# A change to a kernel

A Trainium2 kernel in raw Bass. Each change is traced through the code before it is run; then its result is given, and at the end why.

## The inputs

From the reference program:

~~~python
kernel_name = 'mk_sandwich_d1_jaxref_r2_a587f1'
~~~

The reference program's inputs, by name, type and shape:

~~~text
L0_attn_x: float32 [2, 8192, 512]
L0_attn_W_alpha_w: float32 [512, 512]
L0_attn_W_alpha_b: float32 [512]
L0_attn_W_B_w: float32 [512, 512]
L0_attn_W_B_b: float32 [512]
L0_attn_W_C_w: float32 [512, 512]
L0_attn_W_C_b: float32 [512]
L0_attn_D_param: float32 [512]
L0_attn_ln_w: float32 [512]
L0_attn_ln_b: float32 [512]
L0_ffn_weight: float32 [512, 512]
~~~

## The kernel

This version passes the check below. Parts that the changes do not touch are left out, as marked.

~~~python
from contextlib import ExitStack
import numpy as np
import concourse.bass as bass
from concourse import mybir
ALU = mybir.AluOpType
ACT = mybir.ActivationFunctionType
F32 = mybir.dt.float32
F16 = mybir.dt.float16
AX_X = mybir.AxisListType.X
RMAX = bass.bass_isa.ReduceOp.max
P = 128
EPS = 1e-5
ROUND = 1.5 * 2.0 ** 23
TINY = 1e-30
W_TOP = 2.0 ** 14
N_SCALE = 2.0 ** 11
Z_SCALE = 2.0 ** 10
H_TOP = 2.0 ** 15
LAG_N = 1
LAG_T1 = 2
LAG_AU = 5
LAG_SPLIT = 6
LAG_Y = 9
LAG_Z = 10
LAG_Q = 11
LAG_F = 12
ROUND_BEATS = 16
def gated_scan_ternary_block(nc, x, Wa, ba, WB, bB, WC, bC, D, lw, lb, FW, ident, signs, out):
    B, T, DM = x.shape
    C = DM // P
    G = 4
    TILES = B * T // P
    GT = G * P
    assert B == 2 and C == 4 and DM == 512 and T % (2 * GT) == 0 and C == G
    assert TILES % ROUND_BEATS == 0
    SQ = float(np.sqrt(DM))
    HAD = float(np.float32(1.0 / np.sqrt(DM)))
    XS, DXS, OS, SS = ROUND_BEATS, 8, 4, 16
    with ExitStack() as ctx:
        def sb(name, shape, dt=F32):
            return ctx.enter_context(nc.sbuf_tensor(name, shape, dt))
        def bank(name):
            return ctx.enter_context(nc.psum_tensor(name, [P, DM], F32))
        def sem(name):
            return ctx.enter_context(nc.semaphore(name))
        WaT = sb("WaT", [P, 2, C, DM], F16)
        WBT = sb("WBT", [P, 2, C, DM], F16)
        WCT = sb("WCT", [P, 2, C, DM], F16)
        ternT = sb("ternT", [P, C, DM], F16)
        bias_rows = sb("bias_rows", [P, DM], F16)
        bias_pick = sb("bias_pick", [P, P], F16)
        S128 = sb("S128", [P, P], F16)
        I128 = sb("I128", [P, P])
        I16 = sb("I16", [P, P], F16)
        ones = sb("ones", [P, P])
        Dbc = sb("Dbc", [P, DM])
        swbc = sb("swbc", [P, DM])
        pw = sb("pw", [P, 4])
        xt = sb("xt", [P, XS, DM])
        dx = sb("dx", [P, DXS, DM])
        n1 = sb("n1", [P, 2, DM])
# ... lines 62 to 94 left out
        r1 = sb("r1", [P, SS, 1])
        gr = sb("gr", [P, SS, 1])
# ... lines 97 to 101 left out
        Wa_raw, WB_raw = hf[:, 0, :, :], hf[:, 1, :, :]
        WC_raw = dx[:, 0:C, :]
        FW_raw = dx[:, C:2 * C, :]
        WC_s = xt[:, XS - C:XS, :]
        lwb = ob[:, 0, :]
        lbb = ob[:, 1, :]
        bCb = ob[:, 2, :]
        bCh = sb("bCh", [P, DM], F16)
# ... lines 110 to 114 left out
        wc_m, bc_m, top, gtop, ginv, Gp = [one[:, n:n + 1] for n in range(6)]
        TA, TB, AL, UU, YY, XH, FF, TS = [bank(n) for n in ("TA", "TB", "AL", "UU", "YY", "XH", "FF", "TS")]
        TQ = TS[:, 0:DM // 2].bitcast(F16)
        x_loaded = [sem(f"x_loaded{n}") for n in range(XS)]
        stored = [sem(f"stored{n}") for n in range(OS)]
        (wa_loaded, wb_loaded, wc_loaded, fw_loaded, memset_done,
         prep_v, w_scaled, w_turned, w_hi, w_lo, squares_done, norms_done, top_done, wc_hi,
         bnx_done, aggx_done, tx_done, powx_done, nbx_done, r1_done, er_done, n1_done,
# ... lines 123 to 127 left out
         powf_done, nbf_done, fin_done, final_done) = [sem(n) for n in (
            "wa_loaded", "wb_loaded", "wc_loaded", "fw_loaded", "memset_done",
            "prep_v", "w_scaled", "w_turned", "w_hi", "w_lo", "squares_done", "norms_done", "top_done", "wc_hi",
            "bnx_done", "aggx_done", "tx_done", "powx_done", "nbx_done", "r1_done", "er_done", "n1_done",
# ... lines 132 to 137 left out
        def wait(eng, s, count):
            if not isinstance(count, int) or count > 0:
                eng.wait_ge(s, count)
        def live(k0, tile):
            return not isinstance(k0, int) or 0 <= k0 + tile < TILES
        def beats(eng, beat, last=LAG_F + 1):
            for s in range(ROUND_BEATS):
                beat(0, s)
            with eng.Fori(ROUND_BEATS, TILES - ROUND_BEATS + 1, ROUND_BEATS) as k0:
                for s in range(ROUND_BEATS):
                    beat(k0, s)
            for s in range(last):
                beat(TILES, s)
        def rows(k0, n):
            half = n // (2 * G)
            return (n // G) % 2, k0 * (P // 2) + half * GT + (n % G) * P
        block = ctx.enter_context(nc.Block())
        ready = {}
        @block.vector
        def _(dve):
            count = [0]
            def step(ins):
                count[0] += 1
                ins.then_inc(prep_v, 1)
                dve.wait_ge(prep_v, count[0])
            dve.wait_ge(wa_loaded, 6 * 16)
            for W_raw, loaded, badd, b_in, b_out, rm, wi, sa, name, first in (
                    (Wa_raw, None, baw, ba_c, bap, rmA, wiA, saA, "A", 0),
                    (WB_raw, wb_loaded, bBw, bB_c, bBp, rmB, wiB, saB, "B", C)):
                if loaded is not None:
                    dve.wait_ge(loaded, 16)
                for j in range(C):
                    step(nc.vector.scalar_tensor_tensor(out=junk, in0=W_raw[:, j, :], scalar=1.0, in1=lbb,
                                                        op0=ALU.mult, op1=ALU.mult, accum_out=badd[:, j:j + 1]))
                step(nc.vector.tensor_tensor(b_out, badd, b_in, ALU.add))
                step(nc.vector.tensor_tensor(W_raw, W_raw, lwb.unsqueeze(1).broadcast_to([P, C, DM]), ALU.mult))
                step(nc.vector.tensor_reduce(rm, W_raw, AX_X, ALU.max, apply_absolute_value=True))
# ... lines 175 to 179 left out
                ready["s" + name] = count[0]
                if name == "B":
                    step(nc.vector.tensor_scalar(ab, bBp, -1.0, None, ALU.mult))
                    step(nc.vector.tensor_tensor(ab, ab, bBp, ALU.max))
                    dve.wait_ge(norms_done, 1)
                    step(nc.vector.scalar_tensor_tensor(out=sig, in0=nrm, scalar=SQ * 1.001, in1=ab,
                                                        op0=ALU.mult, op1=ALU.add))
                    step(nc.vector.tensor_scalar(sig, sig, T / H_TOP, TINY, ALU.mult, ALU.max))
                    ready["sig"] = count[0]
                    step(nc.vector.reciprocal(isig, sig))
                    step(nc.vector.tensor_tensor(su, saB, isig, ALU.mult))
                    step(nc.vector.tensor_tensor(bu, bBp, isig, ALU.mult))
                    ready["su"] = count[0]
                WT = WaT if name == "A" else WBT
                for j in range(C):
                    bk = (TS, TB)[j % 2]
                    dve.wait_ge(w_hi, first + j + 1)
                    nc.vector.tensor_tensor(WT[:, 1, :, j * P:(j + 1) * P], bk[:, :].rearrange("p (c n) -> p c n", c=C),
                                            WT[:, 0, :, j * P:(j + 1) * P], ALU.subtract).then_inc(w_lo, 1)
            dve.wait_ge(wc_loaded, 3 * 16)
            step(nc.vector.tensor_reduce(bc_m, bCb, AX_X, ALU.max, apply_absolute_value=True))
            dve.wait_ge(w_hi, 3 * C)
            step(nc.vector.tensor_reduce(wc_m, WC_s.rearrange("p c d -> p (c d)"), AX_X, ALU.max,
                                         apply_absolute_value=True))
            step(nc.vector.tensor_tensor(top, wc_m, bc_m, ALU.max))
            ready["top"] = count[0]
            dve.wait_ge(top_done, 1)
            step(nc.vector.tensor_scalar(gtop, gtop, TINY, None, ALU.max))
            step(nc.vector.reciprocal(ginv, gtop))
            step(nc.vector.tensor_scalar(ginv, ginv, W_TOP, None, ALU.mult))
            step(nc.vector.tensor_scalar(Gp, gtop, 1.0 / W_TOP, None, ALU.mult))
            ready["ginv"] = count[0]
            dve.wait_ge(wc_hi, 2)
            step(nc.vector.scalar_tensor_tensor(out=WCT[:, 1, :, :].rearrange("p c d -> p (c d)"),
                                                in0=WC_s.rearrange("p c d -> p (c d)"), scalar=ginv,
                                                in1=WCT[:, 0, :, :].rearrange("p c d -> p (c d)"),
                                                op0=ALU.mult, op1=ALU.subtract))
            step(nc.vector.tensor_copy(bias_rows[0:64, :], bCh[0:64, :]))
            step(nc.vector.scalar_tensor_tensor(out=bias_rows[64:P, :], in0=bCb[64:P, :], scalar=ginv[64:P, :],
                                                in1=bCh[64:P, :], op0=ALU.mult, op1=ALU.subtract))
            ready["WC"] = count[0]
            dve.wait_ge(fw_loaded, 2 * 16)
            step(nc.vector.tensor_reduce(asum, FW_raw, AX_X, ALU.add, apply_absolute_value=True))
            step(nc.vector.tensor_scalar(sc, asum, 1.0 / DM, 1e-5, ALU.mult, ALU.max))
            step(nc.vector.tensor_scalar(hp, sc, 0.5, None, ALU.mult))
            step(nc.vector.tensor_scalar(hn, sc, -0.5, None, ALU.mult))
            step(nc.vector.tensor_scalar(swc, sc, HAD / Z_SCALE, None, ALU.mult))
            for j in range(C):
# ... lines 228 to 231 left out
            for j in range(C):
                step(nc.vector.tensor_scalar(swbc[:, j * P:(j + 1) * P], I128[:, :], swc[:, j:j + 1], None, ALU.mult))
            ready["diag"] = count[0]
            def beat(k0, s):
# ... lines 236 to 273 left out
                if live(k0, f):
                    wait(dve, F_done, k0 + f + 1)
                    wait(dve, fin_done, k0 + f - 1)
                    nc.vector.scalar_tensor_tensor(out=fb[:, f % 2, :], in0=FF[:, :], scalar=qs[:, sf, :],
                                                   in1=swbc[:, :], op0=ALU.mult, op1=ALU.mult).then_inc(fev_done, 1)
                if live(k0, m):
                    wait(dve, aggx_done, k0 + m + 1)
                    nc.vector.tensor_scalar(ve_x[:, sm, 0:1], mv_x[:, sm, 1:2], 1.0 + EPS, EPS * EPS,
                                            ALU.mult, ALU.add)
# ... lines 283 to 289 left out
                if live(k0, y):
                    wait(dve, Y_done, k0 + y + 1)
                    wait(dve, dx_done, k0 + y + 1)
                    wait(dve, er_done, k0 + y + 1)
# ... lines 294 to 317 left out
                if live(k0, m):
                    wait(dve, r1_done, k0 + m + 1)
                    nc.vector.tensor_tensor(gr[:, sm, :], r1[:, sm, :], Gp, ALU.mult)
                    nc.vector.scalar_tensor_tensor(out=er[:, sm, :], in0=r1[:, sm, :], scalar=EPS, in1=r1[:, sm, :],
# ... lines 322 to 355 left out
                if live(k0, y):
                    wait(dve, aggz_done, k0 + y + 1)
                    nc.vector.tensor_scalar(ve_z[:, sy, :], mv_z[:, sy, 1:2], EPS, None, ALU.add).then_inc(tz_done, 1)
            beats(dve, beat)
        @block.tensor
        def _(pe):
            pe.wait_ge(wa_loaded, 6 * 16)
            for turn in range(4 * C):
                bk, j = (TS, TB)[turn % 2], turn % C
                W_raw, columns = ((Wa_raw, True), (WB_raw, True), (WC_raw, False), (FW_raw, True))[turn // C]
                if turn < 2 * C:
                    pe.wait_ge(w_scaled, turn + 1)
                elif turn == 2 * C:
                    pe.wait_ge(wc_loaded, 3 * 16)
                elif turn >= 3 * C:
                    pe.wait_ge(prep_v, ready["tern", j])
                if turn >= 2:
                    pe.wait_ge(w_lo if turn - 2 < 2 * C else w_hi, turn - 1)
                for c in range(C):
                    src = W_raw[:, j, c * P:(c + 1) * P] if columns else W_raw[:, c, j * P:(j + 1) * P]
                    last = nc.tensor.transpose(bk[:, c * P:(c + 1) * P], src, I128[:, :])
                last.then_inc(w_turned, 1)
            pe.wait_ge(prep_v, ready["diag"])
            pe.wait_ge(memset_done, 6)
            pe.wait_ge(w_hi, 4 * C - 1)
            for j in range(C):
                last = nc.tensor.matmul(TS[:, j * P:(j + 1) * P], ones[:, :], swbc[:, j * P:(j + 1) * P],
                                        start=True, stop=True)
            last.then_inc(w_turned, 1)
            def project(bk, WT, a, i_par, done):
                for p, (wh, nh) in enumerate(((0, 0), (1, 0), (0, 1))):
                    for c in range(C):
                        last = nc.tensor.matmul(bk[:, :], WT[:, wh, c, (a % G) * P:(a % G + 1) * P],
                                                nT[:, i_par, nh, c, :], start=p == 0 and c == 0,
                                                stop=p == 2 and c == C - 1)
                last.then_inc(done, 1)
            def beat(k0, s):
# ... lines 393 to 420 left out
                if live(k0, n):
                    wait(pe, q16_done, k0 + n + 1)
                    wait(pe, qT_done, k0 + n)
                    for c in range(C):
                        last = nc.tensor.transpose(TQ[:, c * P:(c + 1) * P], q16[:, n % 2, c * P:(c + 1) * P], I16[:, :])
# ... lines 426 to 442 left out
                if live(k0, n):
                    wait(pe, lo2_done, k0 + n + 1)
                    wait(pe, q_done, k0 + n)
                    for c in range(C):
                        for hl in range(2):
                            last = nc.tensor.matmul(XH[:, c * P:(c + 1) * P], zT[:, n % 2, hl, c * P:(c + 1) * P],
                                                    S128[:, :], start=hl == 0, stop=hl == 1)
                    last.then_inc(XH_done, 1)
            pe.wait_ge(w_hi, 4 * C + 2)
            pe.wait_ge(prep_v, ready["diag"])
            beats(pe, beat)
        @block.scalar
        def _(act):
            act.wait_ge(wa_loaded, 6 * 16)
            for W_raw, WT, wi, name, first in ((Wa_raw, WaT, wiA, "A", 0), (WB_raw, WBT, wiB, "B", C)):
                act.wait_ge(prep_v, ready[name])
                for j in range(C):
                    if name == "B":
                        nc.scalar.activation(n1[:, 0, :], W_raw[:, j, :], ACT.Square,
                                             accum_out=ssq[:, j:j + 1]).then_inc(squares_done, 1)
                        act.wait_ge(squares_done, j + 1)
                    nc.scalar.activation(W_raw[:, j, :], W_raw[:, j, :], ACT.Copy,
                                         scale=wi[:, j:j + 1]).then_inc(w_scaled, 1)
                for j in range(C):
                    act.wait_ge(w_turned, first + j + 1)
                    nc.scalar.activation(WT[:, 0, :, j * P:(j + 1) * P],
                                         (TS, TB)[j % 2][:, :].rearrange("p (c n) -> p c n", c=C),
                                         ACT.Copy).then_inc(w_hi, 1)
            act.wait_ge(prep_v, ready["sig"])
            for j in range(C):
                act.wait_ge(w_turned, 2 * C + j + 1)
                nc.scalar.activation(WC_s[:, j, :], (TS, TB)[j % 2][:, :], ACT.Copy,
                                     scale=sig[:, j:j + 1]).then_inc(w_hi, 1)
            act.wait_ge(prep_v, ready["ginv"])
            nc.scalar.activation(WCT[:, 0, :, :].rearrange("p c d -> p (c d)"), WC_s.rearrange("p c d -> p (c d)"),
                                 ACT.Copy, scale=ginv).then_inc(wc_hi, 1)
            nc.scalar.activation(bCh[:, :], bCb, ACT.Copy, scale=ginv).then_inc(wc_hi, 1)
            for j in range(C):
                act.wait_ge(w_turned, 3 * C + j + 1)
                nc.scalar.activation(ternT[:, :, j * P:(j + 1) * P],
                                     (TS, TB)[j % 2][:, :].rearrange("p (c n) -> p c n", c=C),
                                     ACT.Copy).then_inc(w_hi, 1)
            act.wait_ge(w_turned, 4 * C + 1)
            nc.scalar.activation(swbc[:, :], TS[:, :], ACT.Copy).then_inc(w_hi, 1)
            nc.scalar.activation(I16[:, :], I128[:, :], ACT.Copy).then_inc(w_hi, 1)
            def beat(k0, s):
                a = s - LAG_SPLIT
                if live(k0, a):
# ... lines 491 to 553 left out
                if live(k0, n):
# ... lines 555 to 558 left out
                    nc.scalar.activation(n1[:, n % 2, :], xt[:, n % XS, :], ACT.Identity, bias=nb_x[:, q, :],
                                         scale=rs_x[:, q, 0:1]).then_inc(n1_done, 1)
            beats(act, beat)
        @block.gpsimd
        def _(pool):
# ... lines 564 to 570 left out
            pool.memset(bias_pick[64:65, :], 1.0).then_inc(memset_done, 1)
            pool.wait_ge(memset_done, 6)
            pool.wait_ge(squares_done, C)
            pool.tensor_tensor(nrm, ssq, pw[:, 1:2].broadcast_to([P, C]), ALU.pow).then_inc(norms_done, 1)
            pool.wait_ge(prep_v, ready["top"])
            pool.partition_all_reduce(gtop, top, P, RMAX).then_inc(top_done, 1)
            def halves(ap, stage):
                if stage == 1:
                    return ap[:, 0:DM // 2], ap[:, DM // 2:DM]
                v = ap.rearrange("p (g h b) -> p g h b", g=2, h=2)
                return v[:, :, 0, :], v[:, :, 1, :]
            def beat(k0, s):
# ... lines 583 to 622 left out
                if live(k0, y):
                    q = y % SS
                    wait(pool, tz_done, k0 + y + 1)
                    nc.gpsimd.tensor_tensor(rs_z[:, q, :], ve_z[:, q, :], pw[:, 0:1], ALU.pow).then_inc(powz_done, 1)
            pool.wait_ge(w_hi, 4 * C + 1)
            beats(pool, beat)
        @block.sync
        def _(sp):
            def load(k0, n):
                b, t0 = rows(k0, n)
                wait(sp, final_done, k0 + n - XS + 1)
                sp.dma_start(xt[:, n % XS, :], x[b, bass.ds(t0, P), :]).then_inc(x_loaded[n % XS], 16)
            sp.dma_start(Wa_raw, Wa.rearrange("(j p) d -> p j d", p=P)).then_inc(wa_loaded, 16)
            sp.dma_start(lwb, lw.rearrange("(a d) -> a d", a=1).broadcast_to([P, DM])).then_inc(wa_loaded, 16)
            sp.dma_start(lbb, lb.rearrange("(a d) -> a d", a=1).broadcast_to([P, DM])).then_inc(wa_loaded, 16)
            sp.dma_start(ba_c, ba.rearrange("(j p) -> p j", p=P), allow_slow_non_contiguous=True).then_inc(wa_loaded, 16)
            sp.dma_start(bB_c, bB.rearrange("(j p) -> p j", p=P), allow_slow_non_contiguous=True).then_inc(wa_loaded, 16)
            sp.dma_start(I128[:, :], ident[:, :]).then_inc(wa_loaded, 16)
            load(0, 0)
            sp.dma_start(WB_raw, WB.rearrange("(j p) d -> p j d", p=P)).then_inc(wb_loaded, 16)
            load(0, 1)
            sp.dma_start(WC_raw, WC.rearrange("(j p) d -> p j d", p=P)).then_inc(wc_loaded, 16)
            sp.dma_start(bCb, bC.rearrange("(a d) -> a d", a=1).broadcast_to([P, DM])).then_inc(wc_loaded, 16)
            sp.dma_start(Dbc[:, :], D.rearrange("(a d) -> a d", a=1).broadcast_to([P, DM])).then_inc(wc_loaded, 16)
            sp.dma_start(FW_raw, FW.rearrange("(j p) d -> p j d", p=P)).then_inc(fw_loaded, 16)
            sp.dma_start(S128[:, :], signs[:, :]).then_inc(fw_loaded, 16)
            def beat(k0, s):
                n = s - XS
                if live(k0, n):
                    b, t0 = rows(k0, n)
                    wait(sp, final_done, k0 + n + 1)
                    sp.dma_start(out[b, bass.ds(t0, P), :], ob[:, n % OS, :]).then_inc(stored[n % OS], 16)
                if live(k0, s) and not (isinstance(k0, int) and k0 + s < 2):
                    if isinstance(k0, int) and k0 + s == XS - C:
                        sp.wait_ge(prep_v, ready["WC"])
                    load(k0, s)
            beats(sp, beat, XS)
            for n in range(OS):
                sp.wait_ge(stored[n], 16 * TILES // OS)
_INS = ["L0_attn_x", "L0_attn_W_alpha_w", "L0_attn_W_alpha_b", "L0_attn_W_B_w", "L0_attn_W_B_b", "L0_attn_W_C_w",
        "L0_attn_W_C_b", "L0_attn_D_param", "L0_attn_ln_w", "L0_attn_ln_b", "L0_ffn_weight"]
def kernel(**inputs):
# ... lines 665 to 673 left out
    for name, a in given:
        arrays[f"in_{name}_dram"] = a
        args.append(nc.dram_tensor(f"in_{name}_dram", a.shape, mybir.dt.from_np(a.dtype), kind="ExternalInput").ap())
    x = given[0][1]
    args.append(nc.dram_tensor("out_0_dram", x.shape, mybir.dt.float32, kind="ExternalOutput").ap())
# ... lines 679 to 682 left out
~~~

## The check

Each version is built for the chip and then run in the instruction-level simulator with its race detector on. The run must end, and the outputs must be finite and agree with the reference within bounds. A version can fail by a data race, a semaphore race, a deadlock, NaN or inf, wrong values, a read of memory that it has not written, or a refusal by the build. The simulator fills memory that was never written with NaN and refuses most reads of bytes that still belong to an earlier tile.

## Change 1, to the kernel above

~~~diff
--- before.py
+++ after.py
@@ -100,9 +100,10 @@
         qs = sb("qs", [P, SS, 1])
         qi = sb("qi", [P, SS, 1])
         Wa_raw, WB_raw = hf[:, 0, :, :], hf[:, 1, :, :]
-        WC_raw = dx[:, 0:C, :]
-        FW_raw = dx[:, C:2 * C, :]
-        WC_s = xt[:, XS - C:XS, :]
+        Wa_l, WB_l = xt[:, XS - 2 * C:XS - C, :], xt[:, XS - C:XS, :]
+        WC_raw = sb("WC_raw", [P, C, DM])
+        FW_raw = sb("FW_raw", [P, C, DM])
+        WC_s = WB_l
         lwb = ob[:, 0, :]
         lbb = ob[:, 1, :]
         bCb = ob[:, 2, :]
@@ -114,21 +115,24 @@
         one = sb("one", [P, 8])
         wc_m, bc_m, top, gtop, ginv, Gp = [one[:, n:n + 1] for n in range(6)]
         TA, TB, AL, UU, YY, XH, FF, TS = [bank(n) for n in ("TA", "TB", "AL", "UU", "YY", "XH", "FF", "TS")]
+        turns = (TS, FF)
         TQ = TS[:, 0:DM // 2].bitcast(F16)
         x_loaded = [sem(f"x_loaded{n}") for n in range(XS)]
         stored = [sem(f"stored{n}") for n in range(OS)]
-        (wa_loaded, wb_loaded, wc_loaded, fw_loaded, memset_done,
-         prep_v, w_scaled, w_turned, w_hi, w_lo, squares_done, norms_done, top_done, wc_hi,
-         bnx_done, aggx_done, tx_done, powx_done, nbx_done, r1_done, er_done, n1_done,
+        wa_loaded = [sem(f"wa_loaded{j}") for j in range(C)]
+        wb_loaded = [sem(f"wb_loaded{j}") for j in range(C)]
+        (row_loaded, wc_loaded, fw_loaded, memset_done,
+         prep_v, wl_done, w_scaled, w_turned, w_hi, w_lo, squares_done, norms_done, top_done, wc_hi,
+         bnx_done, aggx_done, tx_done, powx_done, nbx_done, r1_done, er_done, gr_done, n1_done,
          T1_done, hi1_done, lo1_done, AL_done, U_done, sig_done, uev_done, scan_done,
          hhi_done, hlo_done, dx_done, Y_done, yev_done, bny_done, aggy_done, ty_done, powy_done,
          x1_done, bnz_done, cy_done, aggz_done, tz_done, powz_done, nbz_done, z_done,
          bf1_done, bf2_done, T2_done, hi2_done, lo2_done, XH_done, amax_done, step_done,
          recip_done, q_done, q16_done, T3_done, qT_done, F_done, fev_done, bnf_done, aggf_done, tf_done,
          powf_done, nbf_done, fin_done, final_done) = [sem(n) for n in (
-            "wa_loaded", "wb_loaded", "wc_loaded", "fw_loaded", "memset_done",
-            "prep_v", "w_scaled", "w_turned", "w_hi", "w_lo", "squares_done", "norms_done", "top_done", "wc_hi",
-            "bnx_done", "aggx_done", "tx_done", "powx_done", "nbx_done", "r1_done", "er_done", "n1_done",
+            "row_loaded", "wc_loaded", "fw_loaded", "memset_done",
+            "prep_v", "wl_done", "w_scaled", "w_turned", "w_hi", "w_lo", "squares_done", "norms_done", "top_done", "wc_hi",
+            "bnx_done", "aggx_done", "tx_done", "powx_done", "nbx_done", "r1_done", "er_done", "gr_done", "n1_done",
             "T1_done", "hi1_done", "lo1_done", "AL_done", "U_done", "sig_done", "uev_done", "scan_done",
             "hhi_done", "hlo_done", "dx_done", "Y_done", "yev_done", "bny_done", "aggy_done", "ty_done", "powy_done",
             "x1_done", "bnz_done", "cy_done", "aggz_done", "tz_done", "powz_done", "nbz_done", "z_done",
@@ -140,8 +144,10 @@
                 eng.wait_ge(s, count)
         def live(k0, tile):
             return not isinstance(k0, int) or 0 <= k0 + tile < TILES
-        def beats(eng, beat, last=LAG_F + 1):
+        def beats(eng, beat, before, last=LAG_F + 1):
             for s in range(ROUND_BEATS):
+                if s in before:
+                    before[s]()
                 beat(0, s)
             with eng.Fori(ROUND_BEATS, TILES - ROUND_BEATS + 1, ROUND_BEATS) as k0:
                 for s in range(ROUND_BEATS):
@@ -160,78 +166,92 @@
                 count[0] += 1
                 ins.then_inc(prep_v, 1)
                 dve.wait_ge(prep_v, count[0])
-            dve.wait_ge(wa_loaded, 6 * 16)
-            for W_raw, loaded, badd, b_in, b_out, rm, wi, sa, name, first in (
-                    (Wa_raw, None, baw, ba_c, bap, rmA, wiA, saA, "A", 0),
-                    (WB_raw, wb_loaded, bBw, bB_c, bBp, rmB, wiB, saB, "B", C)):
-                if loaded is not None:
-                    dve.wait_ge(loaded, 16)
+            def rows_of(first, loaded, W_raw, W_l, badd, b_in, b_out, rm, wi, sa, name):
                 for j in range(C):
+                    dve.wait_ge(loaded[j], 16)
                     step(nc.vector.scalar_tensor_tensor(out=junk, in0=W_raw[:, j, :], scalar=1.0, in1=lbb,
                                                         op0=ALU.mult, op1=ALU.mult, accum_out=badd[:, j:j + 1]))
+                    dve.wait_ge(wl_done, first + j + 1)
+                    nc.vector.tensor_reduce(rm[:, j:j + 1], W_l[:, j, :], AX_X, ALU.max, apply_absolute_value=True)
                 step(nc.vector.tensor_tensor(b_out, badd, b_in, ALU.add))
-                step(nc.vector.tensor_tensor(W_raw, W_raw, lwb.unsqueeze(1).broadcast_to([P, C, DM]), ALU.mult))
-                step(nc.vector.tensor_reduce(rm, W_raw, AX_X, ALU.max, apply_absolute_value=True))
                 step(nc.vector.tensor_scalar(rm, rm, TINY, None, ALU.max))
                 step(nc.vector.reciprocal(wi, rm))
                 step(nc.vector.tensor_scalar(wi, wi, W_TOP, None, ALU.mult))
                 ready[name] = count[0]
                 step(nc.vector.tensor_scalar(sa, rm, 1.0 / W_TOP, 1.0 / N_SCALE, ALU.mult, ALU.mult))
-                ready["s" + name] = count[0]
-                if name == "B":
-                    step(nc.vector.tensor_scalar(ab, bBp, -1.0, None, ALU.mult))
-                    step(nc.vector.tensor_tensor(ab, ab, bBp, ALU.max))
-                    dve.wait_ge(norms_done, 1)
-                    step(nc.vector.scalar_tensor_tensor(out=sig, in0=nrm, scalar=SQ * 1.001, in1=ab,
-                                                        op0=ALU.mult, op1=ALU.add))
-                    step(nc.vector.tensor_scalar(sig, sig, T / H_TOP, TINY, ALU.mult, ALU.max))
-                    ready["sig"] = count[0]
-                    step(nc.vector.reciprocal(isig, sig))
-                    step(nc.vector.tensor_tensor(su, saB, isig, ALU.mult))
-                    step(nc.vector.tensor_tensor(bu, bBp, isig, ALU.mult))
-                    ready["su"] = count[0]
-                WT = WaT if name == "A" else WBT
+            def low_parts(first, WT):
                 for j in range(C):
-                    bk = (TS, TB)[j % 2]
                     dve.wait_ge(w_hi, first + j + 1)
-                    nc.vector.tensor_tensor(WT[:, 1, :, j * P:(j + 1) * P], bk[:, :].rearrange("p (c n) -> p c n", c=C),
+                    nc.vector.tensor_tensor(WT[:, 1, :, j * P:(j + 1) * P],
+                                            turns[j % 2][:, :].rearrange("p (c n) -> p c n", c=C),
                                             WT[:, 0, :, j * P:(j + 1) * P], ALU.subtract).then_inc(w_lo, 1)
-            dve.wait_ge(wc_loaded, 3 * 16)
-            step(nc.vector.tensor_reduce(bc_m, bCb, AX_X, ALU.max, apply_absolute_value=True))
-            dve.wait_ge(w_hi, 3 * C)
-            step(nc.vector.tensor_reduce(wc_m, WC_s.rearrange("p c d -> p (c d)"), AX_X, ALU.max,
-                                         apply_absolute_value=True))
-            step(nc.vector.tensor_tensor(top, wc_m, bc_m, ALU.max))
-            ready["top"] = count[0]
-            dve.wait_ge(top_done, 1)
-            step(nc.vector.tensor_scalar(gtop, gtop, TINY, None, ALU.max))
-            step(nc.vector.reciprocal(ginv, gtop))
-            step(nc.vector.tensor_scalar(ginv, ginv, W_TOP, None, ALU.mult))
-            step(nc.vector.tensor_scalar(Gp, gtop, 1.0 / W_TOP, None, ALU.mult))
-            ready["ginv"] = count[0]
-            dve.wait_ge(wc_hi, 2)
-            step(nc.vector.scalar_tensor_tensor(out=WCT[:, 1, :, :].rearrange("p c d -> p (c d)"),
-                                                in0=WC_s.rearrange("p c d -> p (c d)"), scalar=ginv,
-                                                in1=WCT[:, 0, :, :].rearrange("p c d -> p (c d)"),
-                                                op0=ALU.mult, op1=ALU.subtract))
-            step(nc.vector.tensor_copy(bias_rows[0:64, :], bCh[0:64, :]))
-            step(nc.vector.scalar_tensor_tensor(out=bias_rows[64:P, :], in0=bCb[64:P, :], scalar=ginv[64:P, :],
-                                                in1=bCh[64:P, :], op0=ALU.mult, op1=ALU.subtract))
-            ready["WC"] = count[0]
-            dve.wait_ge(fw_loaded, 2 * 16)
-            step(nc.vector.tensor_reduce(asum, FW_raw, AX_X, ALU.add, apply_absolute_value=True))
-            step(nc.vector.tensor_scalar(sc, asum, 1.0 / DM, 1e-5, ALU.mult, ALU.max))
-            step(nc.vector.tensor_scalar(hp, sc, 0.5, None, ALU.mult))
-            step(nc.vector.tensor_scalar(hn, sc, -0.5, None, ALU.mult))
-            step(nc.vector.tensor_scalar(swc, sc, HAD / Z_SCALE, None, ALU.mult))
-            for j in range(C):
+            def state_scales():
+                step(nc.vector.tensor_scalar(ab, bBp, -1.0, None, ALU.mult))
+                step(nc.vector.tensor_tensor(ab, ab, bBp, ALU.max))
+                dve.wait_ge(norms_done, 1)
+                step(nc.vector.tensor_tensor(nrm, nrm, rmB, ALU.mult))
+                step(nc.vector.scalar_tensor_tensor(out=sig, in0=nrm, scalar=SQ * 1.001, in1=ab,
+                                                    op0=ALU.mult, op1=ALU.add))
+                step(nc.vector.tensor_scalar(sig, sig, T / H_TOP, TINY, ALU.mult, ALU.max))
+                ready["sig"] = count[0]
+                step(nc.vector.reciprocal(isig, sig))
+                step(nc.vector.tensor_tensor(su, saB, isig, ALU.mult))
+                step(nc.vector.tensor_tensor(bu, bBp, isig, ALU.mult))
+                ready["su"] = count[0]
+            def wc_scale():
+                dve.wait_ge(wc_loaded, 3 * 16)
+                step(nc.vector.tensor_reduce(bc_m, bCb, AX_X, ALU.max, apply_absolute_value=True))
+                dve.wait_ge(w_hi, 3 * C)
+                step(nc.vector.tensor_reduce(wc_m, WC_s.rearrange("p c d -> p (c d)"), AX_X, ALU.max,
+                                             apply_absolute_value=True))
+                step(nc.vector.tensor_tensor(top, wc_m, bc_m, ALU.max))
+                ready["top"] = count[0]
+                dve.wait_ge(top_done, 1)
+                step(nc.vector.tensor_scalar(gtop, gtop, TINY, None, ALU.max))
+                step(nc.vector.reciprocal(ginv, gtop))
+                step(nc.vector.tensor_scalar(ginv, ginv, W_TOP, None, ALU.mult))
+                step(nc.vector.tensor_scalar(Gp, gtop, 1.0 / W_TOP, None, ALU.mult))
+                ready["ginv"] = count[0]
+            def wc_low():
+                dve.wait_ge(wc_hi, 2)
+                step(nc.vector.scalar_tensor_tensor(out=WCT[:, 1, :, :].rearrange("p c d -> p (c d)"),
+                                                    in0=WC_s.rearrange("p c d -> p (c d)"), scalar=ginv,
+                                                    in1=WCT[:, 0, :, :].rearrange("p c d -> p (c d)"),
+                                                    op0=ALU.mult, op1=ALU.subtract))
+                step(nc.vector.tensor_copy(bias_rows[0:64, :], bCh[0:64, :]))
+                step(nc.vector.scalar_tensor_tensor(out=bias_rows[64:P, :], in0=bCb[64:P, :], scalar=ginv[64:P, :],
+                                                    in1=bCh[64:P, :], op0=ALU.mult, op1=ALU.subtract))
+                ready["WC"] = count[0]
+            def tern_scales():
+                dve.wait_ge(fw_loaded, 2 * 16)
+                step(nc.vector.tensor_reduce(asum, FW_raw[:, :, :], AX_X, ALU.add, apply_absolute_value=True))
+                step(nc.vector.tensor_scalar(sc, asum, 1.0 / DM, 1e-5, ALU.mult, ALU.max))
+                step(nc.vector.tensor_scalar(hp, sc, 0.5, None, ALU.mult))
+                step(nc.vector.tensor_scalar(hn, sc, -0.5, None, ALU.mult))
+                step(nc.vector.tensor_scalar(swc, sc, HAD / Z_SCALE, None, ALU.mult))
+            def tern(j):
                 step(nc.vector.tensor_scalar(junk, FW_raw[:, j, :], hn[:, j:j + 1], None, ALU.is_lt))
                 step(nc.vector.scalar_tensor_tensor(out=FW_raw[:, j, :], in0=FW_raw[:, j, :], scalar=hp[:, j:j + 1],
                                                     in1=junk, op0=ALU.is_gt, op1=ALU.subtract))
                 ready["tern", j] = count[0]
-            for j in range(C):
-                step(nc.vector.tensor_scalar(swbc[:, j * P:(j + 1) * P], I128[:, :], swc[:, j:j + 1], None, ALU.mult))
-            ready["diag"] = count[0]
+            def diagonal():
+                for j in range(C):
+                    step(nc.vector.tensor_scalar(swbc[:, j * P:(j + 1) * P], I128[:, :], swc[:, j:j + 1],
+                                                 None, ALU.mult))
+                ready["diag"] = count[0]
+            def tern_first():
+                tern_scales()
+                tern(0)
+                tern(1)
+            def tern_rest():
+                tern(2)
+                tern(3)
+                diagonal()
+            dve.wait_ge(row_loaded, 5 * 16)
+            rows_of(0, wa_loaded, Wa_raw, Wa_l, baw, ba_c, bap, rmA, wiA, saA, "A")
+            rows_of(C, wb_loaded, WB_raw, WB_l, bBw, bB_c, bBp, rmB, wiB, saB, "B")
+            before = {2: lambda: low_parts(0, WaT), 3: lambda: low_parts(C, WBT), 4: state_scales,
+                      6: wc_scale, 8: wc_low, 9: tern_first, 10: tern_rest}
             def beat(k0, s):
                 y, z, p, f, a = s - LAG_Y, s - LAG_Z, s - LAG_Q, s - LAG_F, s - LAG_SPLIT
                 m = s - LAG_N
@@ -276,6 +296,9 @@
                     wait(dve, fin_done, k0 + f - 1)
                     nc.vector.scalar_tensor_tensor(out=fb[:, f % 2, :], in0=FF[:, :], scalar=qs[:, sf, :],
                                                    in1=swbc[:, :], op0=ALU.mult, op1=ALU.mult).then_inc(fev_done, 1)
+                if live(k0, y):
+                    wait(dve, er_done, k0 + y + 1)
+                    nc.vector.tensor_tensor(gr[:, sy, :], r1[:, sy, :], Gp, ALU.mult).then_inc(gr_done, 1)
                 if live(k0, m):
                     wait(dve, aggx_done, k0 + m + 1)
                     nc.vector.tensor_scalar(ve_x[:, sm, 0:1], mv_x[:, sm, 1:2], 1.0 + EPS, EPS * EPS,
@@ -290,7 +313,7 @@
                 if live(k0, y):
                     wait(dve, Y_done, k0 + y + 1)
                     wait(dve, dx_done, k0 + y + 1)
-                    wait(dve, er_done, k0 + y + 1)
+                    wait(dve, gr_done, k0 + y + 1)
                     wait(dve, bnz_done, k0 + y - 1)
                     nc.vector.scalar_tensor_tensor(out=yb[:, y % 2, :], in0=YY[:, :], scalar=gr[:, sy, :],
                                                    in1=dx[:, y % DXS, :], op0=ALU.mult,
@@ -317,7 +340,6 @@
                     nc.vector.bn_aggr(mv_y[:, sy, :], st_y[:, sy, :]).then_inc(aggy_done, 1)
                 if live(k0, m):
                     wait(dve, r1_done, k0 + m + 1)
-                    nc.vector.tensor_tensor(gr[:, sm, :], r1[:, sm, :], Gp, ALU.mult)
                     nc.vector.scalar_tensor_tensor(out=er[:, sm, :], in0=r1[:, sm, :], scalar=EPS, in1=r1[:, sm, :],
                                                    op0=ALU.mult, op1=ALU.mult).then_inc(er_done, 1)
                 if live(k0, y):
@@ -356,32 +378,47 @@
                 if live(k0, y):
                     wait(dve, aggz_done, k0 + y + 1)
                     nc.vector.tensor_scalar(ve_z[:, sy, :], mv_z[:, sy, 1:2], EPS, None, ALU.add).then_inc(tz_done, 1)
-            beats(dve, beat)
+            beats(dve, beat, before)
         @block.tensor
         def _(pe):
-            pe.wait_ge(wa_loaded, 6 * 16)
-            for turn in range(4 * C):
-                bk, j = (TS, TB)[turn % 2], turn % C
-                W_raw, columns = ((Wa_raw, True), (WB_raw, True), (WC_raw, False), (FW_raw, True))[turn // C]
-                if turn < 2 * C:
-                    pe.wait_ge(w_scaled, turn + 1)
-                elif turn == 2 * C:
+            def turn(n):
+                j = n % C
+                if n < 2 * C:
+                    pe.wait_ge(w_scaled, n + 1)
+                elif n < 3 * C:
                     pe.wait_ge(wc_loaded, 3 * 16)
-                elif turn >= 3 * C:
+                else:
                     pe.wait_ge(prep_v, ready["tern", j])
-                if turn >= 2:
-                    pe.wait_ge(w_lo if turn - 2 < 2 * C else w_hi, turn - 1)
+                if n >= 2:
+                    pe.wait_ge(w_lo if n - 2 < 2 * C else w_hi, n - 1)
                 for c in range(C):
-                    src = W_raw[:, j, c * P:(c + 1) * P] if columns else W_raw[:, c, j * P:(j + 1) * P]
-                    last = nc.tensor.transpose(bk[:, c * P:(c + 1) * P], src, I128[:, :])
+                    if n < 2 * C:
+                        src = (Wa_l, WB_l)[n // C][:, j, c * P:(c + 1) * P]
+                    elif n < 3 * C:
+                        src = WC_raw[:, c, j * P:(j + 1) * P]
+                    else:
+                        src = FW_raw[:, j, c * P:(c + 1) * P]
+                    last = nc.tensor.transpose(turns[n % 2][:, c * P:(c + 1) * P], src, I128[:, :])
                 last.then_inc(w_turned, 1)
-            pe.wait_ge(prep_v, ready["diag"])
+            def row_turn():
+                pe.wait_ge(prep_v, ready["diag"])
+                pe.wait_ge(w_hi, 4 * C - 1)
+                for j in range(C):
+                    last = nc.tensor.matmul(TS[:, j * P:(j + 1) * P], ones[:, :], swbc[:, j * P:(j + 1) * P],
+                                            start=True, stop=True)
+                last.then_inc(w_turned, 1)
+            def turns_of(a, b):
+                for n in range(a, b):
+                    turn(n)
+            def last_turns():
+                turns_of(3 * C + 2, 4 * C)
+                row_turn()
+            pe.wait_ge(row_loaded, 5 * 16)
             pe.wait_ge(memset_done, 6)
-            pe.wait_ge(w_hi, 4 * C - 1)
-            for j in range(C):
-                last = nc.tensor.matmul(TS[:, j * P:(j + 1) * P], ones[:, :], swbc[:, j * P:(j + 1) * P],
-                                        start=True, stop=True)
-            last.then_inc(w_turned, 1)
+            turns_of(0, C)
+            before = {3: lambda: turns_of(C, 2 * C), 4: lambda: turns_of(2 * C, 2 * C + 2),
+                      5: lambda: turns_of(2 * C + 2, 3 * C), 9: lambda: pe.wait_ge(prep_v, ready["WC"]),
+                      10: lambda: turns_of(3 * C, 3 * C + 2), 11: last_turns}
             def project(bk, WT, a, i_par, done):
                 for p, (wh, nh) in enumerate(((0, 0), (1, 0), (0, 1))):
                     for c in range(C):
@@ -419,6 +456,8 @@
                     last.then_inc(Y_done, 1)
                 n = s - LAG_Q
                 if live(k0, n):
+                    if isinstance(k0, int) and k0 + n == 0:
+                        pe.wait_ge(w_hi, 4 * C + 2)
                     wait(pe, q16_done, k0 + n + 1)
                     wait(pe, qT_done, k0 + n)
                     for c in range(C):
@@ -448,43 +487,59 @@
                             last = nc.tensor.matmul(XH[:, c * P:(c + 1) * P], zT[:, n % 2, hl, c * P:(c + 1) * P],
                                                     S128[:, :], start=hl == 0, stop=hl == 1)
                     last.then_inc(XH_done, 1)
-            pe.wait_ge(w_hi, 4 * C + 2)
-            pe.wait_ge(prep_v, ready["diag"])
-            beats(pe, beat)
+            beats(pe, beat, before)
         @block.scalar
         def _(act):
-            act.wait_ge(wa_loaded, 6 * 16)
-            for W_raw, WT, wi, name, first in ((Wa_raw, WaT, wiA, "A", 0), (WB_raw, WBT, wiB, "B", C)):
+            def scale_rows(name, W_l, wi):
                 act.wait_ge(prep_v, ready[name])
                 for j in range(C):
-                    if name == "B":
-                        nc.scalar.activation(n1[:, 0, :], W_raw[:, j, :], ACT.Square,
-                                             accum_out=ssq[:, j:j + 1]).then_inc(squares_done, 1)
-                        act.wait_ge(squares_done, j + 1)
-                    nc.scalar.activation(W_raw[:, j, :], W_raw[:, j, :], ACT.Copy,
+                    nc.scalar.activation(W_l[:, j, :], W_l[:, j, :], ACT.Copy,
                                          scale=wi[:, j:j + 1]).then_inc(w_scaled, 1)
+            def squares():
+                act.wait_ge(w_scaled, 2 * C)
+                for j in range(C):
+                    if j:
+                        act.wait_ge(squares_done, j)
+                    nc.scalar.activation(YY[:, :], WB_l[:, j, :], ACT.Square, scale=1.0 / W_TOP,
+                                         accum_out=ssq[:, j:j + 1]).then_inc(squares_done, 1)
+            def high_parts(first, WT):
                 for j in range(C):
                     act.wait_ge(w_turned, first + j + 1)
                     nc.scalar.activation(WT[:, 0, :, j * P:(j + 1) * P],
-                                         (TS, TB)[j % 2][:, :].rearrange("p (c n) -> p c n", c=C),
+                                         turns[j % 2][:, :].rearrange("p (c n) -> p c n", c=C),
                                          ACT.Copy).then_inc(w_hi, 1)
-            act.wait_ge(prep_v, ready["sig"])
-            for j in range(C):
-                act.wait_ge(w_turned, 2 * C + j + 1)
-                nc.scalar.activation(WC_s[:, j, :], (TS, TB)[j % 2][:, :], ACT.Copy,
-                                     scale=sig[:, j:j + 1]).then_inc(w_hi, 1)
-            act.wait_ge(prep_v, ready["ginv"])
-            nc.scalar.activation(WCT[:, 0, :, :].rearrange("p c d -> p (c d)"), WC_s.rearrange("p c d -> p (c d)"),
-                                 ACT.Copy, scale=ginv).then_inc(wc_hi, 1)
-            nc.scalar.activation(bCh[:, :], bCb, ACT.Copy, scale=ginv).then_inc(wc_hi, 1)
-            for j in range(C):
-                act.wait_ge(w_turned, 3 * C + j + 1)
-                nc.scalar.activation(ternT[:, :, j * P:(j + 1) * P],
-                                     (TS, TB)[j % 2][:, :].rearrange("p (c n) -> p c n", c=C),
-                                     ACT.Copy).then_inc(w_hi, 1)
-            act.wait_ge(w_turned, 4 * C + 1)
-            nc.scalar.activation(swbc[:, :], TS[:, :], ACT.Copy).then_inc(w_hi, 1)
-            nc.scalar.activation(I16[:, :], I128[:, :], ACT.Copy).then_inc(w_hi, 1)
+            def state_scaled(a, b):
+                act.wait_ge(prep_v, ready["sig"])
+                for j in range(a, b):
+                    act.wait_ge(w_turned, 2 * C + j + 1)
+                    nc.scalar.activation(WC_s[:, j, :], turns[j % 2][:, :], ACT.Copy,
+                                         scale=sig[:, j:j + 1]).then_inc(w_hi, 1)
+            def wc_high():
+                act.wait_ge(prep_v, ready["ginv"])
+                nc.scalar.activation(WCT[:, 0, :, :].rearrange("p c d -> p (c d)"),
+                                     WC_s.rearrange("p c d -> p (c d)"), ACT.Copy, scale=ginv).then_inc(wc_hi, 1)
+                nc.scalar.activation(bCh[:, :], bCb, ACT.Copy, scale=ginv).then_inc(wc_hi, 1)
+            def tern_out(a, b):
+                for j in range(a, b):
+                    act.wait_ge(w_turned, 3 * C + j + 1)
+                    nc.scalar.activation(ternT[:, :, j * P:(j + 1) * P],
+                                         turns[j % 2][:, :].rearrange("p (c n) -> p c n", c=C),
+                                         ACT.Copy).then_inc(w_hi, 1)
+            def last_out():
+                tern_out(2, C)
+                act.wait_ge(w_turned, 4 * C + 1)
+                nc.scalar.activation(swbc[:, :], TS[:, :], ACT.Copy).then_inc(w_hi, 1)
+                nc.scalar.activation(I16[:, :], I128[:, :], ACT.Copy).then_inc(w_hi, 1)
+            def third():
+                high_parts(C, WBT)
+                squares()
+            act.preload_act_table(ACT.Sigmoid)
+            scale_rows("A", Wa_l, wiA)
+            high_parts(0, WaT)
+            scale_rows("B", WB_l, wiB)
+            before = {3: third, 4: lambda: state_scaled(0, 2), 5: lambda: state_scaled(2, C),
+                      6: lambda: act.wait_ge(prep_v, ready["su"]), 7: wc_high,
+                      10: lambda: tern_out(0, 2), 11: last_out}
             def beat(k0, s):
                 a = s - LAG_SPLIT
                 if live(k0, a):
@@ -558,7 +613,7 @@
                     wait(act, dx_done, k0 + n - 1)
                     nc.scalar.activation(n1[:, n % 2, :], xt[:, n % XS, :], ACT.Identity, bias=nb_x[:, q, :],
                                          scale=rs_x[:, q, 0:1]).then_inc(n1_done, 1)
-            beats(act, beat)
+            beats(act, beat, before)
         @block.gpsimd
         def _(pool):
             pool.memset(pw[:, 0:1], -0.5).then_inc(memset_done, 1)
@@ -570,10 +625,18 @@
             pool.wait_ge(memset_done, 5)
             pool.memset(bias_pick[64:65, :], 1.0).then_inc(memset_done, 1)
             pool.wait_ge(memset_done, 6)
-            pool.wait_ge(squares_done, C)
-            pool.tensor_tensor(nrm, ssq, pw[:, 1:2].broadcast_to([P, C]), ALU.pow).then_inc(norms_done, 1)
-            pool.wait_ge(prep_v, ready["top"])
-            pool.partition_all_reduce(gtop, top, P, RMAX).then_inc(top_done, 1)
+            pool.wait_ge(row_loaded, 5 * 16)
+            for first, loaded, W_raw, W_l in ((0, wa_loaded, Wa_raw, Wa_l), (C, wb_loaded, WB_raw, WB_l)):
+                for j in range(C):
+                    pool.wait_ge(loaded[j], 16)
+                    nc.gpsimd.tensor_tensor(W_l[:, j, :], W_raw[:, j, :], lwb, ALU.mult).then_inc(wl_done, 1)
+            def norms():
+                pool.wait_ge(squares_done, C)
+                nc.gpsimd.tensor_tensor(nrm, ssq, pw[:, 1:2].broadcast_to([P, C]), ALU.pow).then_inc(norms_done, 1)
+            def common_top():
+                pool.wait_ge(prep_v, ready["top"])
+                pool.partition_all_reduce(gtop, top, P, RMAX).then_inc(top_done, 1)
+            before = {4: norms, 6: common_top, 12: lambda: pool.wait_ge(w_hi, 4 * C + 2)}
             def halves(ap, stage):
                 if stage == 1:
                     return ap[:, 0:DM // 2], ap[:, DM // 2:DM]
@@ -624,27 +687,32 @@
                     q = y % SS
                     wait(pool, tz_done, k0 + y + 1)
                     nc.gpsimd.tensor_tensor(rs_z[:, q, :], ve_z[:, q, :], pw[:, 0:1], ALU.pow).then_inc(powz_done, 1)
-            pool.wait_ge(w_hi, 4 * C + 1)
-            beats(pool, beat)
+            beats(pool, beat, before)
         @block.sync
         def _(sp):
             def load(k0, n):
                 b, t0 = rows(k0, n)
                 wait(sp, final_done, k0 + n - XS + 1)
                 sp.dma_start(xt[:, n % XS, :], x[b, bass.ds(t0, P), :]).then_inc(x_loaded[n % XS], 16)
-            sp.dma_start(Wa_raw, Wa.rearrange("(j p) d -> p j d", p=P)).then_inc(wa_loaded, 16)
-            sp.dma_start(lwb, lw.rearrange("(a d) -> a d", a=1).broadcast_to([P, DM])).then_inc(wa_loaded, 16)
-            sp.dma_start(lbb, lb.rearrange("(a d) -> a d", a=1).broadcast_to([P, DM])).then_inc(wa_loaded, 16)
-            sp.dma_start(ba_c, ba.rearrange("(j p) -> p j", p=P), allow_slow_non_contiguous=True).then_inc(wa_loaded, 16)
-            sp.dma_start(bB_c, bB.rearrange("(j p) -> p j", p=P), allow_slow_non_contiguous=True).then_inc(wa_loaded, 16)
-            sp.dma_start(I128[:, :], ident[:, :]).then_inc(wa_loaded, 16)
-            load(0, 0)
-            sp.dma_start(WB_raw, WB.rearrange("(j p) d -> p j d", p=P)).then_inc(wb_loaded, 16)
-            load(0, 1)
-            sp.dma_start(WC_raw, WC.rearrange("(j p) d -> p j d", p=P)).then_inc(wc_loaded, 16)
-            sp.dma_start(bCb, bC.rearrange("(a d) -> a d", a=1).broadcast_to([P, DM])).then_inc(wc_loaded, 16)
-            sp.dma_start(Dbc[:, :], D.rearrange("(a d) -> a d", a=1).broadcast_to([P, DM])).then_inc(wc_loaded, 16)
-            sp.dma_start(FW_raw, FW.rearrange("(j p) d -> p j d", p=P)).then_inc(fw_loaded, 16)
+            def row(v):
+                return v.rearrange("(a d) -> a d", a=1).broadcast_to([P, DM])
+            sp.dma_start(lwb, row(lw)).then_inc(row_loaded, 16)
+            sp.dma_start(lbb, row(lb)).then_inc(row_loaded, 16)
+            for j in range(C):
+                sp.dma_start(Wa_raw[:, j, :], Wa[j * P:(j + 1) * P, :]).then_inc(wa_loaded[j], 16)
+            sp.dma_start(ba_c, ba.rearrange("(j p) -> p j", p=P), allow_slow_non_contiguous=True).then_inc(row_loaded, 16)
+            sp.dma_start(bB_c, bB.rearrange("(j p) -> p j", p=P), allow_slow_non_contiguous=True).then_inc(row_loaded, 16)
+            sp.dma_start(I128[:, :], ident[:, :]).then_inc(row_loaded, 16)
+            for j in range(C):
+                sp.dma_start(WB_raw[:, j, :], WB[j * P:(j + 1) * P, :]).then_inc(wb_loaded[j], 16)
+            for n in range(C):
+                load(0, n)
+            sp.dma_start(WC_raw[:, :, :], WC.rearrange("(j p) d -> p j d", p=P)).then_inc(wc_loaded, 16)
+            sp.dma_start(bCb, row(bC)).then_inc(wc_loaded, 16)
+            sp.dma_start(Dbc[:, :], row(D)).then_inc(wc_loaded, 16)
+            for n in range(C, 2 * C):
+                load(0, n)
+            sp.dma_start(FW_raw[:, :, :], FW.rearrange("(j p) d -> p j d", p=P)).then_inc(fw_loaded, 16)
             sp.dma_start(S128[:, :], signs[:, :]).then_inc(fw_loaded, 16)
             def beat(k0, s):
                 n = s - XS
@@ -652,11 +720,13 @@
                     b, t0 = rows(k0, n)
                     wait(sp, final_done, k0 + n + 1)
                     sp.dma_start(out[b, bass.ds(t0, P), :], ob[:, n % OS, :]).then_inc(stored[n % OS], 16)
-                if live(k0, s) and not (isinstance(k0, int) and k0 + s < 2):
+                if live(k0, s) and not (isinstance(k0, int) and k0 + s < 2 * C):
+                    if isinstance(k0, int) and k0 + s == XS - 2 * C:
+                        sp.wait_ge(w_turned, C)
                     if isinstance(k0, int) and k0 + s == XS - C:
                         sp.wait_ge(prep_v, ready["WC"])
                     load(k0, s)
-            beats(sp, beat, XS)
+            beats(sp, beat, {}, XS)
             for n in range(OS):
                 sp.wait_ge(stored[n], 16 * TILES // OS)
 _INS = ["L0_attn_x", "L0_attn_W_alpha_w", "L0_attn_W_alpha_b", "L0_attn_W_B_w", "L0_attn_W_B_b", "L0_attn_W_C_w",
~~~

### Trace

1. Hunks in order.
 - Tensors: `Wa_l`, `WB_l` in `xt` slots 8..11 and 12..15. `WC_raw`, `FW_raw` become own tensors of 8 KiB per partition each. `WC_s = WB_l`.
 - `turns = (TS, FF)` replaces `(TS, TB)`. `wa_loaded`, `wb_loaded` become lists of 4. New `row_loaded`, `wl_done`, `gr_done`.
 - `beats` takes `before`, run in the first round only.
 - Vector: preparation split into callbacks at beats 2, 3, 4, 6, 8, 9, 10. `gr` moves from tile m to tile y.
 - Tensor: turns at 3, 4, 5, 10, 11; the wait for `ready["WC"]` at 9; the `w_hi` 4C+2 wait goes into beat 11.
 - Scalar: `squares` into `YY`, a table preload, callbacks at 3, 4, 5, 6, 7, 10, 11.
 - Pool: writes `W_l`; callbacks at 4, 6, 12; the wait `pool.wait_ge(w_hi, 4 * C + 1)` before its beats goes.
 - Sync: weights in row blocks, tiles 0..7 loaded early, a `w_turned` wait at tile 8.

2. Load counts. `row_loaded` gets `lwb`, `lbb`, `ba_c`, `bB_c`, `I128`: 5 × 16 = 80, which is what is awaited. `wc_loaded` gets `WC_raw`, `bCb`, `Dbc`: 48. `fw_loaded` gets 32. Each per-block semaphore gets 16. Only full totals are awaited, which the Trainium skill's DMA page requires, since an intermediate value does not say which bytes landed. Closed.

3. Does `rm` reach its reader complete? The reduce into `rm[:, j:j+1]` has no increment. For j=3 the next instruction is the `b_out` step, whose increment Vector awaits before touching `rm`. The Vector queue is strict FIFO, and the Vector page notes that a semaphore or an intervening instruction removes the stale read; both stand here. Pool's writes into `W_l` are covered by `dve.wait_ge(wl_done, first + j + 1)`. Closed.

4. Deadlock among turns. Turns 0 and 1 need `w_scaled` 1, 2. Turn 2 needs `w_lo` 1, incremented in Vector's callback at 2. Scalar stays inside `high_parts(0, WaT)` at j=2 meanwhile. Vector must pass beats 0 and 1; the printed part for tile 0 awaits `aggx_done` and `r1_done`. The producer of `r1_done` is left out, so no cycle is claimed. At 3, turns 4..7 need `w_scaled` 5..8, given before Scalar's beats, and `w_lo` 3..6; `w_lo` 5 follows `w_hi` 5. At 4, turns 8, 9 need `w_lo` 7, 8. At 5, turns 10, 11 need `w_hi` 9, 10, given by `state_scaled(0, 2)`. Turns 12, 13 need 11, 12; 14, 15 need 13, 14; the row turn needs 15. Every printed dependence of a callback points to the same or an earlier callback, or to work before the beats.

5. Banks. `TS` is next used by `TQ` at beat 11, after `pe.wait_ge(w_hi, 4 * C + 2)`, and w_hi 18 follows both the last `TS` and the last `FF` evacuation. `YY` is written by `squares` at 3. Vector awaits `norms_done`, which follows `squares_done`, before `ready["sig"]`; Tensor awaits the later `ready["WC"]` before beat 9. Closed.

6. `WC_s` over `WB_l`. The first Scalar write awaits `w_turned` 9, so turns 4..7 have read; `ready["sig"]` follows the squares. Tile 8's load awaits `w_turned` 4, so `Wa_l` is read out. Tile 12's load awaits `ready["WC"]`. Closed.

7. Norm arithmetic. `W_l` is W·W_TOP/rm; scaled by 1/W_TOP, squared and summed, then rooted and multiplied by `rmB`, it gives the norm again. `project` at beat 5 follows turn 9's `w_lo` 8 and turn 11's `w_hi` 10, so both halves of `WaT` and `WBT` exist. Closed.

8. `gr`. Tile y awaits `er_done` y+1, given at beat y+1, and multiplies by `Gp`, written at callback 6; y first lives at beat 9. `yb` awaits `gr_done` y+1 in the same beat. The ring of 16 leaves room for the longer life of `r1`. Closed.

9. Removed waits: who orders `Dbc` before its first read? Its only printed writer is `sp.dma_start(Dbc[:, :], row(D)).then_inc(wc_loaded, 16)`, issued after the first four tiles and `WC_raw`. Formerly Vector passed `dve.wait_ge(wc_loaded, 3 * 16)` and Pool passed `w_hi` 17 before any beat. Now the only waits on `wc_loaded` are Tensor's from turn 8, callback 4, and Vector's in `wc_scale`, callback 6.

10. When is `Dbc` first read? The reading instruction is in the omitted part of `beat`. The printed uses fix much of it: `yb` adds `dx` as the D term with no later multiplication by D, and `wait(act, dx_done, k0 + n - 1)` stands before `n1[:, n % 2, :]` is overwritten, so `dx` is made from `n1`. Tile 2's overwrite awaits `dx_done` 1. With `LAG_N` that is Scalar beat 3.

11. Could `dx` of tile 0 come after callback 6 instead? Scalar would be held in beat 3, before `state_scaled(0, 2)`; `w_hi` would stop at 8, while `wc_scale` at Vector's callback 6 awaits 12. That would be a deadlock. So `dx` of tile 0 has to run early, on Vector or Pool, before either has any `wc_loaded` wait behind it.

12. Is there a transitive order? Pool's early waits include `row_loaded`, the weight blocks and `squares_done`; Vector's include `row_loaded`, the weight blocks, `wl_done`, `w_hi` up to 8 and `norms_done`. None descends from turn 8. Arrival of `x_loaded` for a tile issued earlier says nothing about `Dbc`, and the DMA page says nothing orders DMAs across the 16 engines. A private `wc_loaded` wait inside the omitted lines is not shown, and the old version had no need for one. The suspicion stays open as a race on `Dbc`.

13. Remaining places. `S128` lands with `fw_loaded`; Tensor's wait for `ready["tern", 0]` at 10 follows Vector's `fw_loaded` wait. `swbc` and `I16` are covered by `w_hi` 18. The two new tensors add 16 KiB; the total cannot be formed. The Trainium skill does not say anything on `preload_act_table`.

14. Weighing. The turn schedule, banks and reused slots hold. The early `dx` against the `Dbc` load has lost its ordering, on every schedule by dependence; whether the bytes happen to be there decides only between a reported race and an unwritten read. The forecast is a data race on `Dbc`, with an omitted wait as the main doubt.

Verdict before the run: it fails with a data race (chance of passing: 27 in 100).

### Result

The version failed with a data race.

~~~text
RaceCondition: Single-core race (core 0)
READ(Dbc) without proper synchronization with prior op WRITE(Dbc) that updates wc_loaded to 48, but this READ only waited on wc_loaded >= 0. The prior op is SDMA packets on HWDGE queue of SP (qSPDynamicHW) engines 0,1,2,3,4,5,6,7,8,9,10,11,12,13,14,15 (#19 on engine 0).
Prior Instruction I-6776 :  SP DMACopy out=[dt.float32@Dbc_set:[[512, 128], [1, 512]]] in=[dt.float32@in_L0_attn_D_param_dram_set:[[0, 128], [1, 512]]] queue=qSPDynamicHW mode=Copy oob_is_err=True cce_op=AluOpType.bypass single_packet=False ant_dge_precooked=True  update:S[wc_loaded]+=16
Current Instruction I-5971 :  PL TensorTensor wait:S[n1_done]>=1 out=[dt.float32@dx_set:[[4096, 128], [1, 512]]] in=[dt.float32@n1_set:[[1024, 128], [1, 512]], dt.float32@Dbc_set:[[512, 128], [1, 512]]] op=AluOpType.mult  update:S[dx_done]++1
~~~

## Trying a fix

Step 9, with steps 10 to 12, already found this: Pool's product of `n1` and `Dbc`, I-5971, waits only on `n1_done`, while the `Dbc` load I-6776 raises `wc_loaded` to 48. Pool, the reader, has to await all 48 before its beats.

~~~diff
--- before.py
+++ after.py
@@ -631,4 +631,5 @@
                     pool.wait_ge(loaded[j], 16)
                     nc.gpsimd.tensor_tensor(W_l[:, j, :], W_raw[:, j, :], lwb, ALU.mult).then_inc(wl_done, 1)
+            pool.wait_ge(wc_loaded, 3 * 16)
             def norms():
                 pool.wait_ge(squares_done, C)
~~~

Pool then orders every later `Dbc` read after all three loads. No cycle arises: Sync issues those loads, and the four tile loads before them, without a positive wait. No count or space changes. The race stopped the run early, so a second fault in later callbacks, or in a left-out use of an operand, may have been hidden. The printed orders at those places hold, which favours a pass. Chance of passing: 78 in 100.

The patched version passed the check.

The pass bears out the reported cause, a missing wait on Pool for the `Dbc` load, and shows no second fault in this check; the patched version was not run on a chip. The patch cures the race with somewhat more order than the read needs: Pool's beats also wait for `WC_raw` and `bCb`, which share the count. The rest of the change stays.

## Why change 1 failed

Before the change, two waits ahead of Pool's beats carried this order indirectly. `pool.wait_ge(w_hi, 4 * C + 1)` followed Tensor's `pe.wait_ge(wc_loaded, 3 * 16)` through `w_turned`, and `pool.wait_ge(prep_v, ready["top"])` followed Vector's wait for the same count.

The deciding rule is in the Trainium skill's DMA page: data has landed only at the full completion count, and nothing orders DMAs across engines. On a chip Pool could likewise read `Dbc` before it lands and give wrong values; whether it would lose in practice is not run.

The trace in hindsight. Steps 9 to 12 decided it, and they hold. Step 9 does not list Pool's former wait for `ready["top"]`, which carried the same count and now stands at callback 6, too late for the first `dx`.

Steps 10 to 12 inferred the early read because the multiplying line is left out. The message settles that it is on Pool and has no `wc_loaded` wait of its own. Step 4 could not trace the producer of `r1_done`, and step 13 could not form the space total; the patched version's pass shows that neither stops the build or the simulator.

To carry over. When preparation is spread into the main loop and an engine's wait before the loop is deleted or moved into the loop, list every load that wait covered indirectly, and check for each that the first read on that engine is still ordered after the load's full count, by a wait of its own or through another engine that has awaited that count.
